# A change to a kernel

A Trainium2 kernel in raw Bass. Each change is traced through the code before it is run; then its result is given, and at the end why.

## The inputs

From the reference program:

~~~python
kernel_name = 'mk_xattn_ffn_d4_seqx_r4_b090d6'
~~~

The reference program's inputs, by name, type and shape:

~~~text
x: float32 [2, 1024, 256]
ctx_1024: float32 [2, 77, 256]
fside_Bx16xSxS2_0: float32 [2, 16, 1024, 77]
mask_Bx1xS2_ik0: int32 [2, 1, 77]
mask_Bx1xSxS2_bf0: bool [2, 1, 1024, 77]
L0_xattn_Wq: float32 [1024, 256]
L0_xattn_bq: float32 [1024]
L0_xattn_Wk: float32 [1024, 256]
L0_xattn_bk: float32 [1024]
L0_xattn_Wv: float32 [1024, 256]
L0_xattn_bv: float32 [1024]
L0_xattn_Wo: float32 [256, 1024]
L0_xattn_bo: float32 [256]
L0_ffn_W_in: float32 [256, 1024]
L0_ffn_b_in: float32 [1024]
L0_ffn_W_out: float32 [1024, 256]
L0_ffn_b_out: float32 [256]
L1_xattn_Wq: float32 [256, 256]
L1_xattn_Wk: float32 [256, 256]
L1_xattn_Wv: float32 [256, 256]
L1_xattn_Wo: float32 [256, 256]
L1_xattn_W1: float32 [1024, 256]
L1_xattn_b1: float32 [1024]
L1_xattn_W2: float32 [256, 1024]
L1_xattn_b2: float32 [256]
L1_xattn_g1: float32 [256]
L1_xattn_be1: float32 [256]
L1_xattn_g2: float32 [256]
L1_xattn_be2: float32 [256]
L1_ffn_ln1_g: float32 [256]
L1_ffn_ln1_b: float32 [256]
L1_ffn_w_qkv: float32 [256, 768]
L1_ffn_b_qkv: float32 [768]
L1_ffn_w_o: float32 [256, 256]
L1_ffn_b_o: float32 [256]
L1_ffn_ln2_g: float32 [256]
L1_ffn_ln2_b: float32 [256]
L1_ffn_gate_w: float32 [256, 8]
L1_ffn_gate_b: float32 [8]
L1_ffn_W1: float32 [8, 256, 1024]
L1_ffn_b1: float32 [8, 1024]
L1_ffn_W2: float32 [8, 1024, 256]
L1_ffn_b2: float32 [8, 256]
L2_ffn_Wg: float32 [256, 8]
L2_ffn_bg: float32 [8]
L2_ffn_W1: float32 [8, 256, 1024]
L2_ffn_b1: float32 [8, 1024]
L2_ffn_W2: float32 [8, 1024, 256]
L2_ffn_b2: float32 [8, 256]
L3_xattn_wq: float32 [256, 256]
L3_xattn_bq: float32 [256]
L3_xattn_wk: float32 [256, 256]
L3_xattn_bk: float32 [256]
L3_xattn_wv: float32 [256, 256]
L3_xattn_bv: float32 [256]
L3_xattn_wo: float32 [256, 256]
L3_xattn_bo: float32 [256]
L3_ffn_Wr: float32 [256, 8]
L3_ffn_br: float32 [8]
L3_ffn_W1: float32 [8, 256, 1024]
L3_ffn_W2: float32 [8, 1024, 256]
~~~

## The kernel

This version passes the check below. Parts that the changes do not touch are left out, as marked.

~~~python
from contextlib import ExitStack
import concourse.bass as bass
from concourse import mybir
ALU = mybir.AluOpType
ACT = mybir.ActivationFunctionType
F32 = mybir.dt.float32
BF16 = mybir.dt.bfloat16
I32 = mybir.dt.int32
U8 = mybir.dt.uint8
AX = mybir.AxisListType.X
P = 128
BATCH, SEQ, D = 2, 1024, 256
TOK = BATCH * SEQ
NT = TOK // P
KD = D // P
KEYS = 77
HEADS, DK = 16, 16
FF = 1024
FB = FF // P
EXPERTS = 8
CH = 512
# ... lines 22 to 28 stand in the diff
        self.nc, self.dram = nc, dram
        sb = lambda name, shape, dt=F32: ctx.enter_context(nc.sbuf_tensor(name, shape, dt))
        self.x = sb("x_resid", [P, NT, D])
        self.xn = sb("x_norm", [P, NT, D])
        self.xnT = sb("x_normT", [P, KD, TOK])
        self.ctxT = sb("ctxT_sb", [P, KD, BATCH * KEYS])
# ... lines 35 to 41 stand in the diff
        self.taken += 1
        return s
    def stage(self, ctx):
        self.side, self.taken = 1 - self.side, 0
        self.nc.gpsimd.sem_clear(SEM_RANGES[self.side])
        return ctx.enter_context(self.nc.Block())
def bcast(ap, n):
    return ap.unsqueeze(0).broadcast_to([n] + list(ap.shape))
def load_inputs(core):
    nc, dram = core.nc, core.dram
# ... lines 52 to 66 stand in the diff
def layer_norm(core, name, src, dst, dstT=None, gainT=None, shiftT=None, gain=None, shift=None, absmax=None):
    nc = core.nc
    with ExitStack() as ctx:
        sb = lambda n, shape, dt=F32: ctx.enter_context(nc.sbuf_tensor(f"{name}_{n}", shape, dt))
        sem = lambda n: core.semaphore(ctx, f"{name}_{n}")
        stats, moments = sb("stats", [P, NT, 6]), sb("moments", [P, NT, 2])
        std, rstd = sb("std", [P, NT]), sb("rstd", [P, NT])
        stats_done, moments_done, std_done, rstd_done = sem("stats"), sem("moments"), sem("std"), sem("rstd")
        tile_normed, transposed, evacuated, gains_in = sem("normed"), sem("transposed"), sem("evac"), sem("gains")
        affine_done = sem("affine")
        if gainT is not None:
            gT, sT = sb("gainT", [P, KD]), sb("shiftT", [P, KD])
        if gain is not None:
            g_bc, s_bc = sb("gain", [P, D]), sb("shift", [P, D])
        block = core.stage(ctx)
        @block.sync
        def _(sp):
            if gainT is not None:
                sp.dma_start(gT[:], gainT).then_inc(gains_in, 16)
                sp.dma_start(sT[:], shiftT).then_inc(gains_in, 16)
                sp.wait_ge(gains_in, 32)
            if gain is not None:
                sp.dma_start(g_bc[:], bcast(gain, P)).then_inc(gains_in, 16)
                sp.dma_start(s_bc[:], bcast(shift, P)).then_inc(gains_in, 16)
                sp.wait_ge(gains_in, 32)
# ... lines 92 to 140 left out
            def _(pe):
                for g in range(NCH):
                    pe.wait_ge(tile_normed, 4 * g + 4)
                    for k in range(KD):
                        for j in range(4):
                            mm = pe.transpose(core.ps[:, 2 * g + k, j * P:(j + 1) * P],
                                              dst[:, 4 * g + j, k * P:(k + 1) * P], core.ident[:])
                        mm.then_inc(transposed, 1)
# ... lines 149 to 153 left out
        block = core.stage(ctx)
        @block.tensor
        def _(pe):
            for g in range(NCH):
                for k in range(KD):
                    for j in range(4):
                        mm = pe.transpose(core.ps[:, 2 * g + k, j * P:(j + 1) * P],
                                          src[:, 4 * g + j, k * P:(k + 1) * P], core.ident[:])
                    mm.then_inc(transposed, 1)
        @block.vector
        def _(dve):
            for g in range(NCH):
                dve.wait_ge(transposed, 2 * g + 2)
                dve.tensor_copy(dstT[:, 1, g * CH:(g + 1) * CH], core.ps[:, 2 * g + 1, :]).then_inc(evacuated, 1)
        @block.scalar
        def _(act):
            for g in range(NCH):
                act.wait_ge(transposed, 2 * g + 1)
                act.copy(dstT[:, 0, g * CH:(g + 1) * CH], core.ps[:, 2 * g, :]).then_inc(evacuated, 1)
def query_softmax_attention(core):
    nc, dram, ps = core.nc, core.dram, core.ps
    W = BATCH * KEYS
    SCALE = 64 ** -0.5
    with ExitStack() as ctx:
        sb = lambda n, shape, dt=F32: ctx.enter_context(nc.sbuf_tensor(f"a0_{n}", shape, dt))
        sem = lambda n: core.semaphore(ctx, f"a0_{n}")
# ... lines 180 to 184 left out
        gT = sb("gT", [P, KD, W])
# ... lines 186 to 190 left out
        loaded, kv_mm, k_sb, v_sb, g_mm, g_sb = sem("loaded"), sem("kv_mm"), sem("k_sb"), sem("v_sb"), sem("g_mm"), sem("g_sb")
        s_mm, chain, bias_ready, exp_done, v_ready, y_mm, y_sb = (
            sem("s_mm"), sem("chain"), sem("bias"), sem("exp"), sem("v"), sem("y_mm"), sem("y_sb"))
        block = core.stage(ctx)
        @block.sync
        def _(sp):
            for dst, key, pat in ((wkT, "L0_WkT", "(k p) f -> p k f"), (wvT, "L0_WvT", "(k p) f -> p k f"),
                                  (wq, "L0_Wq", "(f p) d -> p f d"), (woT, "L0_WoT", "(f p) d -> p f d")):
                sp.dma_start(dst[:], dram[key].rearrange(pat, p=P)).then_inc(loaded, 16)
            for dst, key in ((bq, "L0_bq"), (bk, "L0_bk"), (bv, "L0_bv")):
                sp.dma_start(dst[:], dram[key]).then_inc(loaded, 16)
            sp.dma_start(bo[:], bcast(dram["L0_bo"], P)).then_inc(loaded, 16)
            sp.wait_ge(loaded, 128)
# ... lines 204 to 257 left out
            def link(ins):
                count[0] += 1
                ins.then_inc(chain, 1)
                dve.wait_ge(chain, count[0])
# ... lines 262 to 290 left out
    nc, dram, ps = core.nc, core.dram, core.ps
    with ExitStack() as ctx:
        sb = lambda n, shape, dt=F32: ctx.enter_context(nc.sbuf_tensor(f"q_{n}", shape, dt))
        sem = lambda n: core.semaphore(ctx, f"q_{n}")
# ... lines 295 to 302 left out
        loaded, chain, wq_done, wT_mm, wT_sb, xq_done = sem("loaded"), sem("chain"), sem("wq"), sem("wT_mm"), sem("wT_sb"), sem("xq")
        xT_mm, xT_sb, h_mm, h_sb, xred, hred, hmax_done, hq_done, y_mm, y_sb, scales_done = (
            sem("xT_mm"), sem("xT_sb"), sem("h_mm"), sem("h_sb"), sem("xred"), sem("hred"), sem("hmax"),
            sem("hq"), sem("y_mm"), sem("y_sb"), sem("scales"))
        block = core.stage(ctx)
        @block.sync
        def _(sp):
            sp.dma_start(w_inT[:], dram["L0_WinT"].rearrange("(f p) d -> p f d", p=P)).then_inc(loaded, 16)
            sp.dma_start(w_out[:], dram["L0_Wout"].rearrange("(f p) d -> p f d", p=P)).then_inc(loaded, 16)
            sp.dma_start(b_in[:], dram["L0_bin"]).then_inc(loaded, 16)
            sp.dma_start(b_out[:], bcast(dram["L0_bout"], P)).then_inc(loaded, 16)
            sp.wait_ge(loaded, 64)
        @block.gpsimd
        def _(pool):
            pool.partition_all_reduce(xs[:, 0:1], xmax[:, 0:1], P, bass.bass_isa.ReduceOp.max).then_inc(xred, 1)
            pool.wait_ge(hmax_done, FB * NCH + 1)
            pool.partition_all_reduce(hs[:, 0:1], hmax[:, 0:1], P, bass.bass_isa.ReduceOp.max).then_inc(hred, 1)
# ... lines 320 to 322 left out
            def link(ins):
                count[0] += 1
                ins.then_inc(chain, 1)
                dve.wait_ge(chain, count[0])
# ... lines 327 to 411 left out
        def _(act):
            act.wait_ge(scales_done, 1)
            act.wait_ge(loaded, 64)
            for n in range(FB * NCH):
                c, f = n // FB, n % FB
                act.wait_ge(h_mm, n + 1)
                act.activation(hid[:, f, c * CH:(c + 1) * CH], ps[:, n % 4, :], ACT.Gelu, bias=b_in[:, f:f + 1],
                               scale=scale[:, f:f + 1]).then_inc(h_sb, 1)
def headed_cross_attention(core, name, wqT, wkT, wvT, woT, out, bias=None, mask=None, bq=None, bk=None, bv=None):
    nc, dram, ps = core.nc, core.dram, core.ps
    W = BATCH * KEYS
    HW = 4 * KEYS
    with ExitStack() as ctx:
        sb = lambda n, shape, dt=F32: ctx.enter_context(nc.sbuf_tensor(f"{name}_{n}", shape, dt))
        sem = lambda n: core.semaphore(ctx, f"{name}_{n}")
# ... lines 427 to 434 left out
        rs, on, oT = sb("rs", [P, 2, HEADS]), sb("on", [P, 2, D]), sb("oT", [P, 2, KD, P])
# ... lines 436 to 441 left out
        loaded, bias_in = sem("loaded"), [sem(f"bias{i}") for i in range(3)]
        q_mm, q_sb, kv_mm, k_sb, kbd_done, v_sb, ones_done, limit_done = (
            sem("q_mm"), sem("q_sb"), sem("kv_mm"), sem("k_sb"), sem("kbd"), sem("v_sb"), sem("ones"), sem("limit"))
        s_mm, s_sb, chain, s_ready, exp_done, pT_mm, pT_sb, o_mm, o_sb, oT_mm, oT_sb, y_mm, y_sb = (
            sem(x) for x in ("s_mm", "s_sb", "chain", "s_ready", "exp", "pT_mm", "pT_sb", "o_mm", "o_sb", "oT_mm", "oT_sb", "y_mm", "y_sb"))
        loads = 5 + (3 if bq is not None else 0) + (1 if mask is not None else 0)
        block = core.stage(ctx)
# ... lines 449 to 466 left out
        def _(pool):
            pool.memset(vh[:, :, :, DK:DK + 1], 1.0).then_inc(ones_done, 1)
        @block.vector
        def _(dve):
            count = [0]
            def link(ins):
                count[0] += 1
                ins.then_inc(chain, 1)
                dve.wait_ge(chain, count[0])
# ... lines 476 to 497 left out
            def scores(t):
# ... lines 499 to 504 left out
                if bias is not None:
                    dve.wait_ge(bias_in[t % 3], 16 * (t // 3 + 1))
                    ins = dve.tensor_tensor(si, raw, bt[:, t % 3, :, :].rearrange("p (c h) k -> p c h k", c=4), ALU.add)
                else:
                    ins = dve.tensor_tensor(si, raw, bt[:, t, :].unsqueeze(1).unsqueeze(1).broadcast_to([P, 4, 4, KEYS]), ALU.min)
# ... lines 510 to 609 left out
def plain_cross_attention(core):
    nc, dram, ps = core.nc, core.dram, core.ps
    with ExitStack() as ctx:
        sb = lambda n, shape, dt=F32: ctx.enter_context(nc.sbuf_tensor(f"a2_{n}", shape, dt))
        sem = lambda n: core.semaphore(ctx, f"a2_{n}")
        ctx_sb = sb("ctx", [KEYS, BATCH, D])
# ... lines 616 to 619 left out
        loaded, s_mm, chain, s_ready, exp_done, rs_done, pT_mm, pT_sb, y_mm, y_sb = (
            sem(x) for x in ("loaded", "s_mm", "chain", "s_ready", "exp", "rs", "pT_mm", "pT_sb", "y_mm", "y_sb"))
        block = core.stage(ctx)
        PER = 4
        @block.sync
        def _(sp):
            sp.dma_start(ctx_sb[:], dram["ctx"].rearrange("b k d -> k b d")).then_inc(loaded, 16)
            sp.dma_start(mi[:], bcast(dram["mask_ik"], P)).then_inc(loaded, 16)
            sp.wait_ge(loaded, 32)
        @block.tensor
        def _(pe):
# ... lines 631 to 642 left out
            for t in range(NT):
                pe.wait_ge(pT_sb, t // 4 + 1)
                if t >= 4:
                    pe.wait_ge(y_sb, t - 3)
                pe.matmul(ps[:, t % 4, 0:D], pT[:, t, :], ctx_sb[:, t // 8, :], start=True, stop=True).then_inc(y_mm, 1)
        @block.scalar
        def _(act):
            for t in range(NT):
                act.wait_ge(s_ready, t // 8 + 1)
                act.activation(p[:, t, :], s[:, t, :], ACT.Exp, accum_out=sums[:, t:t + 1]).then_inc(exp_done, 1)
            for g in range(NT // 4):
                act.wait_ge(pT_mm, g + 1)
                act.copy(pT[:, 4 * g:4 * g + 4, :], ps[0:KEYS, 4 + g, :].rearrange("p (t n) -> p t n", n=P)).then_inc(pT_sb, 1)
        @block.vector
        def _(dve):
            count = [0]
            def link(ins):
                count[0] += 1
                ins.then_inc(chain, 1)
                dve.wait_ge(chain, count[0])
            dve.wait_ge(loaded, 32)
            link(dve.tensor_scalar(mf[:], mi[:], NEG, None, ALU.mult))
            for b in range(BATCH):
                dve.wait_ge(s_mm, 2 * b + 2)
                sb_ = s[:, 8 * b:8 * b + 8, :]
                for c in range(2):
                    link(dve.scalar_tensor_tensor(s[:, 8 * b + 4 * c:8 * b + 4 * c + 4, :],
                                                  ps[:, 2 * b + c, 0:PER * KEYS].rearrange("p (t k) -> p t k", k=KEYS),
                                                  D ** -0.5, mf[:, b, :].unsqueeze(1).broadcast_to([P, 4, KEYS]), ALU.mult, ALU.add))
                link(dve.tensor_reduce(mx[:, 8 * b:8 * b + 8], sb_, AX, ALU.max))
                dve.tensor_tensor(sb_, sb_, mx[:, 8 * b:8 * b + 8].unsqueeze(2).broadcast_to([P, 8, KEYS]), ALU.subtract).then_inc(s_ready, 1)
            dve.wait_ge(exp_done, NT)
            link(dve.reciprocal(rs[:], sums[:]))
            for t in range(NT):
# ... lines 677 to 683 stand in the diff
        sem = lambda n: core.semaphore(ctx, f"{name}_{n}")
        wg_sb, bg_sb, b2_sb = sb("wg", [P, KD, EXPERTS]), sb("bg", [P, EXPERTS]), sb("b2", [EXPERTS, D])
# ... lines 686 to 695 stand in the diff
        @block.sync
        def _(sp):
            sp.dma_start(wg_sb[:], wg.rearrange("(k p) e -> p k e", p=P)).then_inc(loaded, 16)
            sp.dma_start(bg_sb[:], bcast(bg, P)).then_inc(loaded, 16)
# ... lines 700 to 706 stand in the diff
            for t in range(NT):
                for k in range(KD):
# ... lines 709 to 716 stand in the diff
                mm.then_inc(wT_mm, 1)
                pe.wait_ge(wT_sb, 1)
                for t in range(NT):
                    if t >= 2:
                        pe.wait_ge(y_sb, t - 1)
                    pe.matmul(ps[:, 6 + t % 2, 0:D], ewT[:, t, :], b2_sb[:], start=True, stop=True).then_inc(y_mm, 1)
        @block.scalar
        def _(act):
            act.wait_ge(act_in, 1)
            if kind == "top2":
                act.activation(e2[:], m2[:], ACT.Exp).then_inc(act_out, 1)
            else:
                act.activation(t1[:], lg[:], ACT.Sigmoid).then_inc(act_out, 1)
        @block.vector
        def _(dve):
            count = [0]
            def link(ins):
                count[0] += 1
                ins.then_inc(chain, 1)
                dve.wait_ge(chain, count[0])
# ... lines 737 to 742 left out
            dve.wait_ge(loaded, 16 * loads)
# ... lines 744 to 746 left out
            if kind == "top2":
                first_best(lg, m1, t1)
                link(dve.scalar_tensor_tensor(lg[:], t1[:], -3e38, lg[:], ALU.mult, ALU.add))
                first_best(lg, m2, t2)
                dve.tensor_tensor(m2[:], m2[:], m1[:], ALU.subtract).then_inc(act_in, 1)
                dve.wait_ge(act_out, 1)
# ... lines 753 to 761 stand in the diff
                dve.scalar_tensor_tensor(w8[:], t1[:], 0.5, t1[:], ALU.is_gt, ALU.mult).then_inc(w_done, 1)
            else:
# ... lines 764 to 772 stand in the diff
                for t in range(NT):
                    dve.wait_ge(y_mm, t + 1)
                    dve.tensor_tensor(acc[:, t, :], acc[:, t, :], ps[:, 6 + t % 2, 0:D], ALU.add).then_inc(y_sb, 1)
def feed_forward(core, name, experts, w1, b1, w2, func, acc, ew=None):
    nc, dram, ps = core.nc, core.dram, core.ps
    with ExitStack() as ctx:
        sb = lambda n, shape, dt=F32: ctx.enter_context(nc.sbuf_tensor(f"{name}_{n}", shape, dt))
        sem = lambda n: core.semaphore(ctx, f"{name}_{n}")
        B = min(2, experts)
        w1_sb = [sb(f"w1_{u}", [P, KD, FF]) for u in range(B)]
        w2_sb = [sb(f"w2_{u}", [P, FB, D]) for u in range(B)]
        b1_sb = [sb(f"b1_{u}", [P, FB]) for u in range(B)]
        hid = sb("hid", [P, FB, CH])
        w_in = [sem(f"w_in{u}") for u in range(B)]
        w_free, h_mm, h_sb, y_mm, y_sb = sem("w_free"), sem("h_mm"), sem("h_sb"), sem("y_mm"), sem("y_sb")
        HB, YB = 4, 4
        LOADS = 48 if b1 is not None else 32
        block = core.stage(ctx)
        @block.sync
        def _(sp):
            with sp.Fori(0, experts // B) as i:
                for u in range(B):
                    e = i * B + u
                    sp.wait_ge(w_free, e + 1)
                    sp.dma_start(w1_sb[u][:], w1[bass.ds(e, 1)].rearrange("e (k p) f -> p (e k) f", p=P)).then_inc(w_in[u], 16)
                    sp.dma_start(w2_sb[u][:], w2[bass.ds(e, 1)].rearrange("e (f p) d -> p (e f) d", p=P)).then_inc(w_in[u], 16)
                    if b1 is not None:
                        sp.dma_start(b1_sb[u][:], b1[:, bass.ds(e, 1), :].rearrange("p e f -> p (e f)")).then_inc(w_in[u], 16)
        @block.tensor
        def _(pe):
            pe.sem_inc(w_free, B)
            with pe.Fori(0, experts // B) as i:
                for u in range(B):
                    e = i * B + u
                    pe.wait_ge(w_in[u], LOADS * i + LOADS)
                    for c in range(NCH):
# ... lines 809 to 815 left out
                        for t in range(4):
                            pe.wait_ge(y_sb, e * NT + (4 * c + t + 1))
# ... lines 818 to 820 left out
                            mm.then_inc(y_mm, 1)
                    pe.wait_ge(y_mm, e * NT + NT)
                    pe.sem_inc(w_free, 1)
        @block.scalar
        def _(act):
            act.sem_inc(h_sb, HB)
            with act.Fori(0, experts // B) as i:
                for u in range(B):
                    e = i * B + u
                    act.wait_ge(w_in[u], LOADS * i + LOADS)
                    for c in range(NCH):
                        for f in range(FB):
                            act.wait_ge(h_mm, e * (NCH * FB) + (c * FB + f + 1))
                            bias = b1_sb[u][:, f:f + 1] if b1 is not None else 0.0
                            act.activation(hid[:, f, :], ps[:, f % HB, :], func, bias=bias).then_inc(h_sb, 1)
        @block.vector
        def _(dve):
            dve.sem_inc(y_sb, YB)
            with dve.Fori(0, experts // B) as i:
                for u in range(B):
                    e = i * B + u
                    for t in range(NT):
                        dve.wait_ge(y_mm, e * NT + (t + 1))
                        y = ps[:, HB + t % 4, 0:D]
                        if ew is not None:
                            ins = dve.scalar_tensor_tensor(acc[:, t, :], y, ew[:, bass.ds(e, 1), t], acc[:, t, :], ALU.mult, ALU.add)
# ... lines 847 to 852 stand in the diff
def self_attention(core, acc):
    nc, dram, ps = core.nc, core.dram, core.ps
    KT = SEQ // P
    NP = BATCH * HEADS // 2
    with ExitStack() as ctx:
        sb = lambda n, shape, dt=F32: ctx.enter_context(nc.sbuf_tensor(f"sa_{n}", shape, dt))
        sem = lambda n: core.semaphore(ctx, f"sa_{n}")
# ... lines 860 to 862 left out
        on = sb("on", [P, NT, D])
        with ExitStack() as c2:
            sb2 = lambda n, shape, dt=F32: c2.enter_context(nc.sbuf_tensor(f"sp_{n}", shape, dt))
            sem2 = lambda n: core.semaphore(c2, f"sp_{n}")
# ... lines 867 to 871 left out
            loaded, mm_done, q_sb, chain, split, stored, v_mm, v_sb, ones = (
                sem2("loaded"), sem2("mm"), sem2("q_sb"), sem2("chain"), sem2("split"), [sem2("stored0"), sem2("stored1")], sem2("v_mm"), sem2("v_sb"), sem2("ones"))
# ... lines 874 to 907 left out
            def _(pool):
                pool.memset(vh[:, :, :, DK:DK + 1], 1.0).then_inc(ones, 1)
            @block.scalar
            def _(act):
                act.wait_ge(loaded, 48)
                for n in range(NQ):
                    j = n // NCH
                    act.wait_ge(mm_done, n + 1)
                    if n >= 2:
                        act.wait_ge(split, n - 1)
                    act.activation(q32[:, n % 2, :], ps[:, n % 4, :], ACT.Identity, bias=bqk[:, j:j + 1]).then_inc(q_sb, 1)
# ... lines 919 to 921 left out
                def link(ins):
                    count[0] += 1
                    ins.then_inc(chain, 1)
                    dve.wait_ge(chain, count[0])
# ... lines 926 to 939 left out
        with ExitStack() as c3:
# ... lines 941 to 958 left out
            def _(sp):
                def load_stack(s, u):
                    b, hp = s // (HEADS // 2), s % (HEADS // 2)
                    rows = lambda w_, i: parts[w_, i, hp * 2 * DK:(hp + 1) * 2 * DK, b * SEQ:(b + 1) * SEQ].rearrange("(h p) n -> p h n", p=DK)
# ... lines 963 to 977 left out
            def _(pool):
                for u in range(2):
                    pool.memset(ks[u][SR:SR + PARTS, :, :], 1.0).then_inc(ones_in, 1)
# ... lines 981 to 1049 left out
            def _(dve):
                count = [0]
                def link(ins):
                    count[0] += 1
                    ins.then_inc(chain, 1)
                    dve.wait_ge(chain, count[0])
# ... lines 1056 to 1075 left out
                def finish(s):
# ... lines 1077 to 1080 left out
                    for h in range(2):
                        dst = on[:, b * KT:(b + 1) * KT, (2 * hp + h) * DK:(2 * hp + h + 1) * DK].rearrange("p (g j) d -> p j g d", g=2)
                        ins = dve.tensor_tensor(dst, o[:, :, 2 * h:2 * h + 2, 0:DK],
# ... lines 1084 to 1095 left out
def token_projection(core, name, w, b, acc):
    nc, ps = core.nc, core.ps
    with ExitStack() as ctx:
        w_sb = ctx.enter_context(nc.sbuf_tensor(f"{name}_w", [P, KD, D], F32))
        b_sb = ctx.enter_context(nc.sbuf_tensor(f"{name}_b", [P, D], F32))
        loaded, bias_done, y_mm, y_sb = (core.semaphore(ctx, f"{name}_{n}") for n in ("loaded", "bias", "y_mm", "y_sb"))
        block = core.stage(ctx)
        @block.sync
        def _(sp):
            sp.dma_start(w_sb[:], w.rearrange("(k p) d -> p k d", p=P)).then_inc(loaded, 16)
            sp.dma_start(b_sb[:], bcast(b, P)).then_inc(loaded, 16)
            sp.wait_ge(loaded, 32)
        @block.tensor
        def _(pe):
            pe.wait_ge(loaded, 32)
            for t in range(NT):
                if t >= 4:
                    pe.wait_ge(y_sb, t - 3)
                for k in range(KD):
                    mm = pe.matmul(ps[:, t % 4, 0:D], core.xnT[:, k, t * P:(t + 1) * P], w_sb[:, k, :], start=(k == 0), stop=(k == KD - 1))
                mm.then_inc(y_mm, 1)
        @block.vector
        def _(dve):
            dve.wait_ge(loaded, 32)
            dve.tensor_tensor(acc[:], acc[:], b_sb[:].unsqueeze(1).broadcast_to([P, NT, D]), ALU.add).then_inc(bias_done, 1)
            dve.wait_ge(bias_done, 1)
            for t in range(NT):
                dve.wait_ge(y_mm, t + 1)
                dve.tensor_tensor(acc[:, t, :], acc[:, t, :], ps[:, t % 4, 0:D], ALU.add).then_inc(y_sb, 1)
def add_to(core, name, dst, src, row=None):
# ... lines 1126 to 1131 left out
        loaded = core.semaphore(ctx, f"{name}_loaded")
        block = core.stage(ctx)
        @block.sync
        def _(sp):
            if row is not None:
                sp.dma_start(row_sb[:], bcast(row, P)).then_inc(loaded, 16)
                sp.wait_ge(loaded, 16)
        @block.vector
        def _(dve):
            if row is not None:
                dve.wait_ge(loaded, 16)
            dve.tensor_tensor(dst[:], dst[:], src if row is not None else src[:], ALU.add).then_inc(done, 1)
def store_output(core):
    nc = core.nc
    with ExitStack() as ctx:
        stored = core.semaphore(ctx, "out_stored")
        block = core.stage(ctx)
        @block.sync
        def _(sp):
            sp.dma_start(core.dram["out"].rearrange("b (t p) d -> p (b t) d", p=P), core.x[:]).then_inc(stored, 16)
            sp.wait_ge(stored, 16)
def program(nc, dram, stages=range(1, 9)):
    with ExitStack() as ctx:
        core = Core(nc, ctx, dram)
        x, xn, xnT = core.x, core.xn, core.xnT
# ... lines 1157 to 1160 left out
        if 2 in stages:
            with nc.sbuf_tensor("xmax", [P, 1], F32) as xmax:
                layer_norm(core, "n1", x, xn, absmax=xmax)
                quantised_ffn(core, xmax)
        if 3 in stages:
            layer_norm(core, "n2", x, xn, xnT)
            headed_cross_attention(core, "a1", dram["L1_WqT"], dram["L1_WkT"], dram["L1_WvT"], dram["L1_WoT"], xn, bias=dram["bias"])
            with nc.sbuf_tensor("l1_h", [P, NT, D], F32) as h:
                layer_norm(core, "n3", xn, h, xnT, gainT=dram["L1_g1"], shiftT=dram["L1_be1"])
            add_to(core, "b2", xn, None, row=dram["L1_b2"])
            feed_forward(core, "f1", 1, dram["L1_W1T"], dram["L1_b1"], dram["L1_W2T"], ACT.Gelu, xn)
            layer_norm(core, "n4", xn, xn, gain=dram["L1_g2"], shift=dram["L1_be2"])
            add_to(core, "r1", x, xn)
        if 4 in stages:
            layer_norm(core, "n5", x, xn)
# ... lines 1176 to 1187 stand in the diff
        if 6 in stages:
            layer_norm(core, "n9", x, xn, xnT)
            with nc.sbuf_tensor("ew2", [P, EXPERTS, NT], F32) as ew:
                expert_weights(core, "g2", "threshold", dram["L2_Wg"], dram["L2_bg"], ew, dram["L2_b2"], x)
                feed_forward(core, "m2", EXPERTS, dram["L2_W1"], dram["L2_b1"], dram["L2_W2"], ACT.Relu, x, ew)
        if 7 in stages:
            layer_norm(core, "n10", x, xn, xnT)
            add_to(core, "bo3", x, None, row=dram["L3_bo"])
# ... lines 1196 to 1205 stand in the diff
    g = lambda n: np.asarray(inputs[n])
    t = lambda n: np.ascontiguousarray(np.swapaxes(np.asarray(inputs[n]), -1, -2))
    a = {}
    a["x"] = g("x")
    a["ctx"] = g("ctx_1024")
    a["ctxT"] = np.ascontiguousarray(g("ctx_1024").reshape(BATCH * KEYS, D).T)
# ... lines 1212 to 1240 left out
        a[n] = a[n].reshape(-1, P).T
    for n in ("L1_b1", "L1f_b1", "L2_b1"):
        a[n] = a[n].reshape(-1, FB, P).transpose(2, 0, 1)
    return {k: np.ascontiguousarray(v) for k, v in a.items()}
def constants():
    import numpy as np
# ... lines 1247 to 1255 stand in the diff
    import concourse.bacc as _bacc
    from concourse import mybir as _mybir
    from concourse.bass_utils import run_bass_kernel_spmd as _run
    nc = _bacc.Bacc("TRN2", target_bir_lowering=False, num_devices=1)
    arrays = {**laid_out(inputs), **constants()}
    dram = {n: nc.dram_tensor(n, a.shape, _mybir.dt.from_np(a.dtype), kind="ExternalInput").ap() for n, a in arrays.items()}
# ... lines 1262 to 1266 left out
~~~

## The check

Each version is built for the chip and then run in the instruction-level simulator with its race detector on. The run must end, and the outputs must be finite and agree with the reference within bounds. A version can fail by a data race, a semaphore race, a deadlock, NaN or inf, wrong values, a read of memory that it has not written, or a refusal by the build. The simulator fills memory that was never written with NaN and refuses most reads of bytes that still belong to an earlier tile.

## Change 1, to the kernel above

~~~diff
--- before.py
+++ after.py
@@ -22,7 +22,8 @@
 NCH = TOK // CH
 EPS = 1e-5
 NEG = -1e9
-SEM_RANGES = (range(140, 190), range(190, 240))
+SEM_RANGES = (range(130, 175), range(175, 220))
+LONG_SEMS = 220
 ROUND = 12582912.0
 class Core:
     def __init__(self, nc, ctx, dram):
@@ -35,7 +36,10 @@
         self.ident = sb("ident", [P, P])
         self.ident_bf = sb("ident_bf", [P, P], BF16)
         self.ps = ctx.enter_context(nc.psum_tensor("banks", [P, 8, CH], F32))
-        self.side, self.taken = 0, 0
+        self.side, self.taken, self.long = 0, 0, LONG_SEMS
+    def lasting_semaphore(self, name):
+        self.long += 1
+        return self.nc.alloc_semaphore(name=name, num=self.long - 1)
     def semaphore(self, ctx, name):
         s = self.nc.alloc_semaphore(name=name, num=SEM_RANGES[self.side][self.taken])
         ctx.callback(self.nc.release_semaphore, s)
@@ -52,15 +56,22 @@
     with ExitStack() as ctx:
         loaded = core.semaphore(ctx, "in_loaded")
         ident_ready = core.semaphore(ctx, "in_ident")
+        zeros_ready, zeroed = core.semaphore(ctx, "in_zeros"), core.semaphore(ctx, "in_zeroed")
         block = core.stage(ctx)
         @block.sync
         def _(sp):
             sp.dma_start(core.x[:], dram["x"].rearrange("b (t p) d -> p (b t) d", p=P)).then_inc(loaded, 16)
             sp.dma_start(core.ident[:], dram["identity"]).then_inc(loaded, 16)
             sp.dma_start(core.ctxT[:], dram["ctxT"].rearrange("(k p) n -> p k n", p=P)).then_inc(loaded, 16)
+            sp.wait_ge(zeros_ready, 1)
+            all_rows = dram["scratch_rows"].rearrange("(n p) d -> p n d", p=P)
+            for n in range(0, all_rows.shape[1], 8):
+                sp.dma_start(all_rows[:, n:n + 8, :], core.xn[:, 0:8, :]).then_inc(zeroed, 16)
+            sp.wait_ge(zeroed, 16 * (all_rows.shape[1] // 8))
             sp.wait_ge(loaded, 48)
         @block.vector
         def _(dve):
+            dve.memset(core.xn[:, 0:8, :], 0.0).then_inc(zeros_ready, 1)
             dve.wait_ge(loaded, 48)
             dve.tensor_copy(core.ident_bf[:], core.ident[:]).then_inc(ident_ready, 1)
             dve.wait_ge(ident_ready, 1)
@@ -677,7 +688,15 @@
                 dve.wait_ge(y_mm, t + 1)
                 dve.scalar_tensor_tensor(core.x[:, t, :], ps[:, t % 4, 0:D], rs[:, t:t + 1], core.x[:, t, :],
                                          ALU.mult, ALU.add).then_inc(y_sb, 1)
-def expert_weights(core, name, kind, wg, bg, ew, b2, acc):
+class Routing:
+    def __init__(self, core, ctx, name, choices):
+        sb = lambda n, shape, dt=F32: ctx.enter_context(core.nc.sbuf_tensor(f"{name}_{n}", shape, dt))
+        self.choices = choices
+        self.slots = choices * NT + EXPERTS
+        self.place = sb("place", [P, choices, NT], I32)
+        self.weight = sb("weight", [P, choices, NT])
+        self.expert = sb("expert", [1, self.slots], I32)
+def expert_weights(core, name, kind, wg, bg, ew, b2, acc, routing=None):
     nc, dram, ps = core.nc, core.dram, core.ps
     with ExitStack() as ctx:
         sb = lambda n, shape, dt=F32: ctx.enter_context(nc.sbuf_tensor(f"{name}_{n}", shape, dt))
@@ -686,10 +705,24 @@
         rank = sb("rank", [P, EXPERTS])
         lg, t1, t2 = (sb(n, [P, NT, EXPERTS]) for n in ("lg", "t1", "t2"))
         m1, m2, r1, e2 = (sb(n, [P, NT]) for n in ("m1", "m2", "r1", "e2"))
-        w8, ewT = sb("w8", [P, NT, EXPERTS]), sb("ewT", [EXPERTS, NT, P])
+        w8 = sb("w8", [P, NT, EXPERTS])
+        if b2 is not None:
+            ewT = sb("ewT", [EXPERTS, NT, P])
+        if routing is not None:
+            before = sb("before", [P, P])
+            ones = sb("ones", [P, P])
+            chosen = sb("chosen", [P, NT, EXPERTS])
+            base = sb("base", [P, NT + 1, EXPERTS])
+            cum = [sb(f"cum{i}", [P, EXPERTS]) for i in range(2)]
+            start = sb("start", [P, EXPERTS])
+            pf = sb("pf", [P, NT])
+            slot_ids = sb("slot_ids", [1, routing.slots])
+            past = sb("past", [1, routing.slots, EXPERTS])
+            ef = sb("ef", [1, routing.slots])
+            chosen_done, rank_mm, place_done, rows_out = sem("chosen"), sem("rank_mm"), sem("place"), core.lasting_semaphore(f"{name}_rows_out")
         loaded, g_mm, chain, act_in, act_out, w_done, wT_mm, wT_sb, y_mm, y_sb = (
             sem(x) for x in ("loaded", "g_mm", "chain", "act_in", "act_out", "w", "wT_mm", "wT_sb", "y_mm", "y_sb"))
-        loads = 3 + (b2 is not None)
+        loads = 3 + (b2 is not None) + 2 * (routing is not None)
         block = core.stage(ctx)
         per_token = lambda v: v[:].unsqueeze(2).broadcast_to([P, NT, EXPERTS])
         per_expert = lambda v: v[:].unsqueeze(1).broadcast_to([P, NT, EXPERTS])
@@ -700,7 +733,20 @@
             sp.dma_start(rank[:], bcast(dram["rank"], P)).then_inc(loaded, 16)
             if b2 is not None:
                 sp.dma_start(b2_sb[:], b2).then_inc(loaded, 16)
+            if routing is not None:
+                sp.dma_start(before[:], dram["before"]).then_inc(loaded, 16)
+                sp.dma_start(slot_ids[:], dram["slot_ids"][0:routing.slots].unsqueeze(0)).then_inc(loaded, 16)
             sp.wait_ge(loaded, 16 * loads)
+        if routing is not None:
+            @block.gpsimd
+            def _(pool):
+                pool.memset(ones[:], 1.0).then_inc(chosen_done, 1)
+                for k in range(routing.choices):
+                    pool.wait_ge(place_done, k + 1)
+                    for t in range(NT):
+                        pool.indirect_dma_start(dram["scratch_rows"], bass.IndirectOffsetOnAxis(ap=routing.place[:, k, t:t + 1], axis=0),
+                                                core.xn[:, t, :], None, bounds_check=(routing.slots - 1) * P + P - 1).then_inc(rows_out, 16)
+                pool.wait_ge(rows_out, 16 * routing.choices * NT)
         @block.tensor
         def _(pe):
             pe.wait_ge(loaded, 16 * loads)
@@ -709,8 +755,13 @@
                     mm = pe.matmul(ps[:, 0, t * EXPERTS:(t + 1) * EXPERTS], core.xnT[:, k, t * P:(t + 1) * P], wg_sb[:, k, :],
                                    start=(k == 0), stop=(k == KD - 1))
             mm.then_inc(g_mm, 1)
+            if routing is not None:
+                pe.wait_ge(chosen_done, 2)
+                pe.matmul(ps[:, 5, 0:NT * EXPERTS], before[:], chosen[:].rearrange("p t e -> p (t e)"), start=True, stop=True)
+                pe.matmul(ps[:, 5, NT * EXPERTS:2 * NT * EXPERTS], ones[:], chosen[:].rearrange("p t e -> p (t e)"),
+                          start=True, stop=True).then_inc(rank_mm, 1)
             if b2 is not None:
-                pe.wait_ge(w_done, 2)
+                pe.wait_ge(w_done, 1)
                 for g in range(NT // 4):
                     for j in range(4):
                         mm = pe.transpose(ps[0:EXPERTS, 1 + g, j * P:(j + 1) * P], w8[:, 4 * g + j, :], core.ident[:])
@@ -753,9 +804,13 @@
                 link(dve.tensor_scalar(m1[:], e2[:], 1.0, None, ALU.add))
                 link(dve.reciprocal(m1[:], m1[:]))
                 link(dve.tensor_tensor(m2[:], e2[:], m1[:], ALU.mult))
-                link(dve.tensor_tensor(t1[:], t1[:], per_token(m1), ALU.mult))
-                link(dve.tensor_tensor(t2[:], t2[:], per_token(m2), ALU.mult))
-                dve.tensor_tensor(w8[:], t1[:], t2[:], ALU.add).then_inc(w_done, 1)
+                link(dve.tensor_tensor(chosen[:], t1[:], per_token(m1), ALU.mult))
+                link(dve.tensor_tensor(lg[:], t2[:], per_token(m2), ALU.mult))
+                dve.tensor_tensor(w8[:], chosen[:], lg[:], ALU.add).then_inc(w_done, 1)
+                link(dve.tensor_copy(routing.weight[:, 0, :], m1[:]))
+                link(dve.tensor_copy(routing.weight[:, 1, :], m2[:]))
+                dve.wait_ge(w_done, 1)
+                dve.tensor_tensor(chosen[:], t1[:], t2[:], ALU.add).then_inc(chosen_done, 1)
             elif kind == "threshold":
                 dve.sem_inc(act_in, 1)
                 dve.wait_ge(act_out, 1)
@@ -764,9 +819,39 @@
                 dve.sem_inc(act_in, 1)
                 dve.wait_ge(act_out, 1)
                 first_best(t1, m1, t2)
-                dve.tensor_tensor(w8[:], t2[:], per_token(m1), ALU.mult).then_inc(w_done, 1)
-            dve.wait_ge(w_done, 1)
-            dve.tensor_copy(ew[:].rearrange("p e t -> p t e"), w8[:]).then_inc(w_done, 1)
+                link(dve.tensor_copy(routing.weight[:, 0, :], m1[:]))
+                dve.tensor_copy(chosen[:], t2[:]).then_inc(chosen_done, 1)
+            if routing is not None:
+                link(dve.memset(base[:, 0, :], 0.0))
+                dve.wait_ge(rank_mm, 1)
+                counts = ps[:, 5, :].rearrange("p (i t e) -> p i t e", i=4, e=EXPERTS)
+                for t in range(NT):
+                    link(dve.tensor_tensor(base[:, t + 1, :], base[:, t, :], counts[:, 1, t, :], ALU.add))
+                link(dve.tensor_scalar(cum[0][:], base[:, NT, :], 1.0 / P, (P - 1) / P - 0.5 + 0.5 / P, ALU.mult, ALU.add))
+                link(dve.tensor_scalar(cum[0][:], cum[0][:], ROUND, ROUND, ALU.add, ALU.subtract))
+                link(dve.tensor_copy(start[:], cum[0][:]))
+                for i, n in enumerate((1, 2, 4)):
+                    a, b = cum[i % 2], cum[1 - i % 2]
+                    link(dve.tensor_copy(b[:, 0:n], a[:, 0:n]))
+                    link(dve.tensor_tensor(b[:, n:], a[:, n:], a[:, 0:EXPERTS - n], ALU.add))
+                ends = cum[1]
+                link(dve.tensor_tensor(start[:], ends[:], start[:], ALU.subtract))
+                link(dve.tensor_scalar(start[:], start[:], float(P), None, ALU.mult))
+                link(dve.tensor_tensor(base[:, 0:NT, :], base[:, 0:NT, :], counts[:, 0], ALU.add))
+                link(dve.tensor_tensor(base[:, 0:NT, :], base[:, 0:NT, :], per_expert(start), ALU.add))
+                for k, onehot in enumerate((t1, t2) if kind == "top2" else (t2,)):
+                    link(dve.tensor_tensor(onehot[:], onehot[:], base[:, 0:NT, :], ALU.mult))
+                    link(dve.tensor_reduce(pf[:], onehot[:], AX, ALU.add))
+                    dve.tensor_copy(routing.place[:, k, :], pf[:]).then_inc(place_done, 1)
+                    dve.wait_ge(place_done, k + 1)
+                link(dve.tensor_tensor(past[:], ends[0:1, :].unsqueeze(1).broadcast_to([1, routing.slots, EXPERTS]),
+                                       slot_ids[:].unsqueeze(2).broadcast_to([1, routing.slots, EXPERTS]), ALU.is_le))
+                link(dve.tensor_reduce(ef[:], past[:], AX, ALU.add))
+                link(dve.tensor_scalar(ef[:], ef[:], EXPERTS - 1.0, None, ALU.min))
+                link(dve.tensor_copy(routing.expert[:], ef[:]))
+            else:
+                dve.wait_ge(w_done, 1)
+                dve.tensor_copy(ew[:].rearrange("p e t -> p t e"), w8[:]).then_inc(w_done, 1)
             if b2 is not None:
                 dve.wait_ge(wT_mm, 1)
                 dve.tensor_copy(ewT[:].rearrange("e (g t) p -> e g (t p)", g=4), ps[0:EXPERTS, 1:5, :]).then_inc(wT_sb, 1)
@@ -847,6 +932,167 @@
                         else:
                             ins = dve.tensor_tensor(acc[:, t, :], acc[:, t, :], y, ALU.add)
                         ins.then_inc(y_sb, 1)
+def load_experts(core, ctx, name, w1, b1, w2):
+    nc = core.nc
+    sb = lambda n, shape: ctx.enter_context(nc.sbuf_tensor(f"{name}_{n}", shape, F32))
+    w1_sb, w2_sb = sb("w1", [P, EXPERTS, KD, FF]), sb("w2", [P, EXPERTS, FB, D])
+    b1_sb = sb("b1", [P, EXPERTS, FB]) if b1 is not None else None
+    arrived = core.lasting_semaphore(f"{name}_experts_in")
+    for e in range(EXPERTS):
+        nc.sync.dma_start(w1_sb[:, e, :, :], w1[e].rearrange("(k p) f -> p k f", p=P)).then_inc(arrived, 16)
+        nc.sync.dma_start(w2_sb[:, e, :, :], w2[e].rearrange("(f p) d -> p f d", p=P)).then_inc(arrived, 16)
+    if b1 is not None:
+        nc.sync.dma_start(b1_sb[:], b1).then_inc(arrived, 16)
+    return w1_sb, b1_sb, w2_sb, arrived, 16 * (2 * EXPERTS + (b1 is not None))
+def routed_feed_forward(core, name, experts, routing, func, acc, gT=None, sT=None):
+    nc, dram, ps = core.nc, core.dram, core.ps
+    w1_sb, b1_sb, w2_sb, experts_in, experts_all = experts
+    S = routing.slots
+    with ExitStack() as ctx:
+        sb = lambda n, shape, dt=F32: ctx.enter_context(nc.sbuf_tensor(f"{name}_{n}", shape, dt))
+        sem = lambda n: core.semaphore(ctx, f"{name}_{n}")
+        rows, rowsT = sb("rows", [P, 2, D]), sb("rowsT", [P, 2, KD, P])
+        h, hT = sb("h", [P, FF]), sb("hT", [P, FB, P])
+        y = sb("y", [P, 2, D])
+        bias = sb("bias", [P, FB])
+        if gT is not None:
+            g_sb, s_sb = sb("gT", [P, KD]), sb("sT", [P, KD])
+        rows_in, y_out = [sem("rows_in0"), sem("rows_in1")], [sem("y_out0"), sem("y_out1")]
+        loaded, rT_mm, rT_sb, h_mm, h_sb, hT_mm, hT_sb, y_mm, y_sb, bias_in = (
+            sem(n) for n in ("loaded", "rT_mm", "rT_sb", "h_mm", "h_sb", "hT_mm", "hT_sb", "y_mm", "y_sb", "bias"))
+        block = core.stage(ctx)
+        R_BANK, H_BANK, HT_BANK, Y_BANK = 0, 1, 3, 5
+        def each_tile(eng, step):
+            with eng.Fori(0, S // 2) as i:
+                for u in range(2):
+                    step(i * 2 + u, u)
+        @block.sync
+        def _(sp):
+            if gT is not None:
+                sp.dma_start(g_sb[:], gT).then_inc(loaded, 16)
+                sp.dma_start(s_sb[:], sT).then_inc(loaded, 16)
+                sp.wait_ge(loaded, 32)
+            def load(s, u):
+                sp.wait_ge(rT_mm, s + 1)
+                sp.dma_start(rows[:, u, :], dram["scratch_rows"].rearrange("(s p) d -> p s d", p=P)[:, bass.ds(s, 1), :]
+                             .rearrange("p s d -> p (s d)")).then_inc(rows_in[u], 16)
+            each_tile(sp, load)
+        @block.tensor
+        def _(pe):
+            expert_of = {}
+            def transpose_rows(s, u):
+                pe.wait_ge(rows_in[u], (s // 2) * 16 + 16 if isinstance(s, int) else (s - u) * 8 + 16)
+                pe.wait_ge(rT_sb, s + 1)
+                for k in range(KD):
+                    mm = pe.transpose(ps[:, R_BANK, k * P:(k + 1) * P], rows[:, u, k * P:(k + 1) * P], core.ident[:])
+                mm.then_inc(rT_mm, 1)
+            def first(s, u):
+                pe.wait_ge(rT_sb, s + 2)
+                pe.wait_ge(h_sb, s * 2 + 2)
+                e = pe.value_load(routing.expert[0:1, bass.ds(s, 1)], min_val=0, max_val=EXPERTS - 1)
+                for c in range(2):
+                    for k in range(KD):
+                        mm = pe.matmul(ps[:, H_BANK + c, :], rowsT[:, u, k, :], w1_sb[:, bass.ds(e, 1), k, c * CH:(c + 1) * CH],
+                                       start=(k == 0), stop=(k == KD - 1))
+                    mm.then_inc(h_mm, 1)
+            def turn(s, u):
+                for c in range(2):
+                    pe.wait_ge(h_sb, s * 2 + (c + 3))
+                    for j in range(4):
+                        f = 4 * c + j
+                        mm = pe.transpose(ps[:, HT_BANK + c, j * P:(j + 1) * P], h[:, f * P:(f + 1) * P], core.ident[:])
+                    mm.then_inc(hT_mm, 1)
+            def second(s, u):
+                pe.wait_ge(hT_sb, s * 2 + 3)
+                pe.wait_ge(y_sb, s + 2)
+                e = pe.value_load(routing.expert[0:1, bass.ds(s, 1)], min_val=0, max_val=EXPERTS - 1)
+                for f in range(FB):
+                    mm = pe.matmul(ps[:, Y_BANK, 0:D], hT[:, f, :], w2_sb[:, bass.ds(e, 1), f, :], start=(f == 0), stop=(f == FB - 1))
+                mm.then_inc(y_mm, 1)
+            pe.wait_ge(experts_in, experts_all)
+            pe.sem_inc(rT_mm, 2)
+            def step(s, u):
+                transpose_rows(s, u)
+                first(s, u)
+                turn(s, u)
+                second(s, u)
+            each_tile(pe, step)
+        @block.vector
+        def _(dve):
+            if gT is not None:
+                dve.wait_ge(loaded, 32)
+            dve.sem_inc(rT_sb, 1)
+            dve.sem_inc(h_sb, 2)
+            def step(s, u):
+                dve.wait_ge(rT_mm, s + 3)
+                if gT is not None:
+                    for k in range(KD):
+                        ins = dve.tensor_scalar(rowsT[:, u, k, :], ps[:, R_BANK, k * P:(k + 1) * P], g_sb[:, k:k + 1], s_sb[:, k:k + 1],
+                                                ALU.mult, ALU.add)
+                    ins.then_inc(rT_sb, 1)
+                else:
+                    dve.tensor_copy(rowsT[:, u, :, :].rearrange("p k n -> p (k n)"), ps[:, R_BANK, 0:D]).then_inc(rT_sb, 1)
+                if b1_sb is not None:
+                    e = dve.value_load(routing.expert[0:1, bass.ds(s, 1)], min_val=0, max_val=EXPERTS - 1)
+                    dve.wait_ge(hT_sb, s * 2 + 1)
+                    dve.tensor_scalar(bias[:], b1_sb[:, bass.ds(e, 1), :].rearrange("p e f -> p (e f)"), 0.0, None, ALU.add).then_inc(bias_in, 1)
+                for c in range(2):
+                    dve.wait_ge(h_mm, s * 2 + (c + 1))
+                    dve.tensor_copy(h[:, c * CH:(c + 1) * CH], ps[:, H_BANK + c, :]).then_inc(h_sb, 1)
+            each_tile(dve, step)
+        @block.scalar
+        def _(act):
+            act.sem_inc(y_sb, 2)
+            for u in range(2):
+                act.sem_inc(y_out[u], 16)
+            act.sem_inc(hT_sb, 1)
+            def step(s, u):
+                if b1_sb is not None:
+                    act.wait_ge(bias_in, s + 1)
+                for c in range(2):
+                    act.wait_ge(hT_mm, s * 2 + (c + 1))
+                    if b1_sb is not None:
+                        for j in range(4):
+                            f = 4 * c + j
+                            ins = act.activation(hT[:, f, :], ps[:, HT_BANK + c, j * P:(j + 1) * P], func, bias=bias[:, f:f + 1])
+                    else:
+                        ins = act.activation(hT[:, 4 * c:4 * c + 4, :].rearrange("p f n -> p (f n)"), ps[:, HT_BANK + c, :], func)
+                    ins.then_inc(hT_sb, 1)
+                act.wait_ge(y_mm, s + 1)
+                act.wait_ge(y_out[u], (s - u) * 8 + 16)
+                act.copy(y[:, u, :], ps[:, Y_BANK, 0:D]).then_inc(y_sb, 1)
+                act.wait_ge(y_sb, s + 3)
+                act.dma_start(dram["scratch_results"].rearrange("(s p) d -> p s d", p=P)[:, bass.ds(s, 1), :]
+                              .rearrange("p s d -> p (s d)"), y[:, u, :]).then_inc(y_out[u], 16)
+            each_tile(act, step)
+            for u in range(2):
+                act.wait_ge(y_out[u], 16 * (S // 2) + 16)
+    with ExitStack() as ctx:
+        sb = lambda n, shape, dt=F32: ctx.enter_context(nc.sbuf_tensor(f"{name}c_{n}", shape, dt))
+        R = 4
+        res = sb("res", [P, R, D])
+        res_in, added = [core.lasting_semaphore(f"{name}_res_in{i}") for i in range(R)], core.semaphore(ctx, f"{name}_added")
+        block = core.stage(ctx)
+        @block.gpsimd
+        def _(pool):
+            for t in range(NT):
+                for k in range(routing.choices):
+                    n = t * routing.choices + k
+                    if n >= R:
+                        pool.wait_ge(added, n - R + 1)
+                    pool.indirect_dma_start(res[:, n % R, :], None, dram["scratch_results"][0:S * P, :],
+                                            bass.IndirectOffsetOnAxis(ap=routing.place[:, k, t:t + 1], axis=0),
+                                            bounds_check=S * P - 1).then_inc(res_in[n % R], 16)
+        @block.vector
+        def _(dve):
+            for t in range(NT):
+                for k in range(routing.choices):
+                    n = t * routing.choices + k
+                    dve.wait_ge(res_in[n % R], 16 * (n // R + 1))
+                    if k:
+                        dve.wait_ge(added, n)
+                    dve.scalar_tensor_tensor(acc[:, t, :], res[:, n % R, :], routing.weight[:, k, t:t + 1], acc[:, t, :],
+                                             ALU.mult, ALU.add).then_inc(added, 1)
 PARTS = 3
 PROD = ((0, 0), (0, 1), (1, 0), (1, 1), (0, 2), (2, 0))
 SR = len(PROD) * DK
@@ -1176,12 +1422,13 @@
             with nc.sbuf_tensor("l1f_h", [P, NT, D], F32) as h:
                 layer_norm(core, "n6", xn, h, xnT, gainT=dram["L1f_ln1_g"], shiftT=dram["L1f_ln1_b"])
             self_attention(core, xn)
-            with nc.sbuf_tensor("l1f_h2", [P, NT, D], F32) as h:
-                layer_norm(core, "n7", xn, h, xnT, gainT=dram["L1f_ln2_g"], shiftT=dram["L1f_ln2_b"])
-            add_to(core, "r2", x, xn)
-            with nc.sbuf_tensor("ew1", [P, EXPERTS, NT], F32) as ew:
-                expert_weights(core, "g1", "top2", dram["L1f_gate_w"], dram["L1f_gate_b"], ew, dram["L1f_b2"], x)
-                feed_forward(core, "m1", EXPERTS, dram["L1f_W1"], dram["L1f_b1"], dram["L1f_W2"], ACT.Relu, x, ew)
+            with ExitStack() as layer:
+                experts = load_experts(core, layer, "e1", dram["L1f_W1"], dram["L1f_b1"], dram["L1f_W2"])
+                routing = Routing(core, layer, "r1", 2)
+                add_to(core, "r2", x, xn)
+                layer_norm(core, "n7", xn, xn, xnT, gainT=dram["L1f_ln2_g"], shiftT=dram["L1f_ln2_b"])
+                expert_weights(core, "g1", "top2", dram["L1f_gate_w"], dram["L1f_gate_b"], None, dram["L1f_b2"], x, routing)
+                routed_feed_forward(core, "m1", experts, routing, ACT.Relu, x, dram["L1f_ln2_g"], dram["L1f_ln2_b"])
         if 5 in stages:
             layer_norm(core, "n8", x, xn, xnT)
             plain_cross_attention(core)
@@ -1196,10 +1443,12 @@
             headed_cross_attention(core, "a3", dram["L3_wq"], dram["L3_wk"], dram["L3_wv"], dram["L3_wo"], x, mask=dram["mask_bf"],
                                    bq=dram["L3_bq"], bk=dram["L3_bk"], bv=dram["L3_bv"])
         if 8 in stages:
-            layer_norm(core, "n11", x, xn, xnT)
-            with nc.sbuf_tensor("ew3", [P, EXPERTS, NT], F32) as ew:
-                expert_weights(core, "g3", "top1", dram["L3_Wr"], dram["L3_br"], ew, None, x)
-                feed_forward(core, "m3", EXPERTS, dram["L3_W1"], None, dram["L3_W2"], ACT.Gelu, x, ew)
+            with ExitStack() as layer:
+                experts = load_experts(core, layer, "e3", dram["L3_W1"], None, dram["L3_W2"])
+                routing = Routing(core, layer, "r3", 1)
+                layer_norm(core, "n11", x, xn, xnT)
+                expert_weights(core, "g3", "top1", dram["L3_Wr"], dram["L3_br"], None, None, x, routing)
+                routed_feed_forward(core, "m3", experts, routing, ACT.Gelu, x)
         store_output(core)
 def laid_out(inputs):
     import numpy as np
@@ -1247,9 +1496,13 @@
     return {
         "identity": np.eye(P, dtype=np.float32),
         "head_of": (np.arange(P)[:, None] // DK == np.arange(8)[None]).astype(np.float32),
+        "before": np.triu(np.ones((P, P), np.float32), 1),
+        "slot_ids": np.arange(2 * NT + EXPERTS, dtype=np.float32),
         "rank": np.arange(EXPERTS, 0, -1).astype(np.float32),
     }
 def scratch(nc, dram):
+    dram["scratch_rows"] = nc.dram_tensor("scratch_rows", ((2 * NT + EXPERTS) * P, D), F32).ap()
+    dram["scratch_results"] = nc.dram_tensor("scratch_results", ((2 * NT + EXPERTS) * P, D), F32).ap()
     dram["scratch_parts"] = nc.dram_tensor("scratch_parts", (2, PARTS, D, TOK), BF16).ap()
     dram["scratch_max"] = nc.dram_tensor("scratch_max", (PARTS, BATCH * HEADS // 2, 2, SEQ), BF16).ap()
 def kernel(**inputs):
~~~

### Trace

1. The diff in order.
- `SEM_RANGES` becomes 130-174 and 175-219; lasting semaphores start at 220.
- `load_inputs` zeroes `scratch_rows` from `xn[:, 0:8, :]`, using `zeros_ready` and `zeroed`.
- `Routing` holds `place`, `weight`, `expert`.
- `expert_weights` gains `before`, `ones`, `chosen`, `base`, `cum`, bank 5 counts and a Pool scatter. The PE wait on `w_done` drops from 2 to 1, and the `ew` copy moves to the else branch.
- `load_experts` issues weight DMAs outside a block.
- `routed_feed_forward` uses banks 0 to 5 and then a gather through `res`.
- Stages 4 and 8 use these; constants and two DRAM scratch tensors are added.

2. Semaphore numbers. Lasting ones are `e1` 1, `g1` 1, `m1` 4, and the same for stage 8: 12 in all, 220 to 231. `stage` never clears them. None is reused, so starting values are not stale. Each range holds 45. The largest printed stage, `headed_cross_attention`, takes 4 + 8 + 13 = 25; the second half of self attention has its list left out. The routed block takes 14. Nothing printed overflows.

3. Zeroing. `memset(...).then_inc(zeros_ready, 1)` precedes the SP reads. `scratch_rows` is (32 + 8) * 128 rows, so `all_rows` has 40 in dim 1: DMAs at n = 0, 8, 16, 24, 32, wait 80. All 40 tiles are written, so rows that no token fills are finite later. In stage 8 they are zeros or old rows, also finite, and no token's place names them.

4. Space in stage 4, in bytes. Core: 3 * 16384 + 1232 + 512 + 256 = 51152. Experts: 65536 + 65536 + 256. Routing: 416. Sum 182896. `expert_weights` adds about 15.5 KB, of which `ewT` is 8192. About 198.5 KB lies under about 208 KiB, and the margin is above 5 KiB. The routed block needs about 14.5 KB.

5. Expert DMA. `nc.sync.dma_start` is placed after the self-attention block, whose buffers it reuses, on the same footing as the `sem_clear` between blocks. Does DVE read `b1_sb` without waiting? DVE's first wait is `rT_mm` 3; PE gives 2 by `sem_inc` only after `wait_ge(experts_in, experts_all)`, then 1 by a transpose. `experts_all` is 16 * 17 = 272 in stage 4 and 256 in stage 8, matching the issued DMAs. That read is ordered.

6. Norm order. `r2` adds `xn` to `x` first, then `n7` overwrites `xn` in place, as `n4` already does. `xn` then holds rows without gain. The routed block applies `g_sb` and `s_sb` per feature after the transpose, where features sit on partitions. The scatter therefore carries the right values.

7. `w_done`. PE reads only `w8`, so threshold 1 suffices. For "threshold" the `ew` copy is a later reader of `w8`, and nothing overwrites it. In top2, `chosen` first holds a product; `wait_ge(w_done, 1)` stands before it is overwritten with `t1 + t2`. `chosen_done` gets one from Pool's `ones` and one from DVE; waiting for 2 requires both.

8. Bank 5. Two matmuls with `start=True` write columns 0-127 and 128-255. Neither accumulates afterward, and the Trainium skill page on PSUM says a first matmul clears bits, not data, so the first result stays. `before[k, m] = 1` for k < m gives the count of earlier partitions. DVE reads after `rank_mm` 1 while PE goes on to banks 1-4 and 6-7. No bank is shared.

9. Places. The rounding offset is 127/128 - 0.5 + 1/256 = 0.49609375. Totals 0, 1, 128, 129 give 0.496, 0.504, 1.496, 1.504, rounding to 0, 1, 1, 2: a ceiling. Cumulative steps 1, 2, 4 run cum0 to cum1, to cum0, to cum1, and `ends = cum[1]` is right. Used tiles are at most 32 + 7 = 39 under 40, or 16 + 7 = 23 under 24. `t1` is altered only after `rank_mm`, which follows the reading of it. `pf` is rewritten only after `wait_ge(place_done, k + 1)`.

10. Scatter. 32 or 16 indirect DMAs write unique rows, and Pool waits for the full `rows_out`. Could unordered writes to one DRAM tensor count as overlap? The actual rows are disjoint; only a detector that takes the whole tensor as the target would object, and that behaviour is not printed.

11. Routed loop, s = 0, 1, 2. SP waits `rT_mm` 1, 2, 3; with the initial 2, row slot 0 is reloaded after transpose 0. PE waits `rows_in` 16, 16, 32 and `rT_sb` 1, 2, 3; bank 0 is free each time. `first` waits `h_sb` 2, 4, 6, so banks 1 and 2 are evacuated. `turn` waits 3 and 4 at s = 0. Banks 3 and 4 are free because `second(s-1)` waited `hT_sb` 2s + 1. `second` waits `y_sb` 2, 3, 4: bank 5 is free.

12. Other sides. DVE's bias write waits `hT_sb` 2s + 1, all activations of s-1. ACT's `hT` overwrite follows its `y_mm` wait for s-1. The `h` overwrite waits for `h_mm` of s, issued after the turn of s-1; the Trainium skill page on TensorE says matmuls complete in program order. `y[u]` waits `y_out` 16, 16, 32. The last trip, s = 39, needs `y_out[1]` 16 * 19 + 16 = 320, from the initial 16 plus 19 DMAs. The final wait, 336, is reachable. No cycle appears.

13. `y_out` gets `sem_inc` 16 before any DMA. The Trainium skill page on DMA asks that a DMA semaphore be 0 at first DMA use. The counts are consistent and ACT itself orders the two, but this remains a deviation. Whether anything in the check enforces it is not shown.

14. Operands. `w1_sb[:, bass.ds(e, 1), k, ...]` is [128, 1, 512] against an output of [128, 512]: 512 elements each, in one bank. Dim 0 stays the partition. A strict shape comparison could refuse this; nothing printed shows one.

15. Gather. `res` slot n % 4 is refilled after `added` n - 3, meaning op n-4 finished. DVE waits 16 * (n // 4 + 1). For k = 1, `added` n orders the accumulation into `acc`. All `scratch_results` rows up to S * 128 were written, with `y_out` waited at the end.

16. Weighing. No certain fault is found. The remaining risks are the unprinted treatment of indirect writes, the preset DMA semaphore and the extra size-1 dimension. The riskiest new access is the `rows` reload against the transposes, closed by `sp.wait_ge(rT_mm, s + 1)`. The forecast is a pass.

Verdict before the run: it passes the check (chance of passing: 69 in 100).

### Result

The version passed the check.

## Why change 1 passed

A near version failed with a semaphore race:

~~~text
SemaphoreRace: Pool (I-10809) drains, which waits for semaphore $143 m1_res_in3 to reach 640, the software DGE's count for the DMAs it queued on it, but the semaphore is at 128 after being decremented or cleared without a dma_reset: on hardware Pool is still waiting (dma_reset the semaphore before clearing it).
~~~

From that version to this one (the hunks that bear on the fault; 2 others are left out):

~~~diff
--- before.py
+++ after.py
@@ -23,5 +23,6 @@
 EPS = 1e-5
 NEG = -1e9
-SEM_RANGES = (range(140, 190), range(190, 240))
+SEM_RANGES = (range(130, 175), range(175, 220))
+LONG_SEMS = 220
 ROUND = 12582912.0
 class Core:
@@ -36,8 +37,8 @@
         self.ident_bf = sb("ident_bf", [P, P], BF16)
         self.ps = ctx.enter_context(nc.psum_tensor("banks", [P, 8, CH], F32))
-        self.side, self.taken, self.long = 0, 0, 240
-    def next_long_semaphore(self):
+        self.side, self.taken, self.long = 0, 0, LONG_SEMS
+    def lasting_semaphore(self, name):
         self.long += 1
-        return self.long - 1
+        return self.nc.alloc_semaphore(name=name, num=self.long - 1)
     def semaphore(self, ctx, name):
         s = self.nc.alloc_semaphore(name=name, num=SEM_RANGES[self.side][self.taken])
@@ -719,5 +720,5 @@
             past = sb("past", [1, routing.slots, EXPERTS])
             ef = sb("ef", [1, routing.slots])
-            chosen_done, rank_mm, place_done, rows_out = sem("chosen"), sem("rank_mm"), sem("place"), sem("rows_out")
+            chosen_done, rank_mm, place_done, rows_out = sem("chosen"), sem("rank_mm"), sem("place"), core.lasting_semaphore(f"{name}_rows_out")
         loaded, g_mm, chain, act_in, act_out, w_done, wT_mm, wT_sb, y_mm, y_sb = (
             sem(x) for x in ("loaded", "g_mm", "chain", "act_in", "act_out", "w", "wT_mm", "wT_sb", "y_mm", "y_sb"))
@@ -1071,5 +1072,5 @@
         R = 4
         res = sb("res", [P, R, D])
-        res_in, added = [core.semaphore(ctx, f"{name}_res_in{i}") for i in range(R)], core.semaphore(ctx, f"{name}_added")
+        res_in, added = [core.lasting_semaphore(f"{name}_res_in{i}") for i in range(R)], core.semaphore(ctx, f"{name}_added")
         block = core.stage(ctx)
         @block.gpsimd
~~~

The easiest place to break was the reuse of a semaphore that Pool's indirect DMAs increment. Here `rows_out` and every `res_in` come from `core.lasting_semaphore`. `num=self.long - 1` hands out 220 to 231 once each, outside both `SEM_RANGES` that `sem_clear(SEM_RANGES[self.side])` clears.

The near version took both from `core.semaphore`. `rows_out` was the fourth semaphore in `g1`, and `res_in3` the fourth in the gather stage, two stages later and so on the same side. Both therefore get number 143 when that side is 140 to 189.

The scatter queued 2 * 16 = 32 DMAs on it, 512. The gather queued 32 / 4 = 8, 128. The software DGE's count was 512 + 128 = 640, while the cleared semaphore stood at 128, exactly as the message says. That the earlier user was `g1`'s `rows_out` is likely, since the message names only `m1_res_in3`; the sums fit.

The rule comes from the message and the reuse shown: a semaphore with queued software-DGE DMAs must have a `dma_reset` before it is cleared and reused. The DMA page asks for a dedicated semaphore that is 0 at first use and is waited on in multiples of 16. The ordinary waits in the new blocks also hold by count.

On a chip. No chip run of this version is shown, and a pass in the simulator leaves that open.

The trace in hindsight. The forecast was right. Step 2 came nearest: it found 12 lasting semaphores, 220 to 231, never cleared and never reused. It treated this as a matter of stale starting values and missed the software DGE's running count, so the deciding risk was closed only by half.

Step 5 is false where it says "DVE's first wait is `rT_mm` 3": in stage 4 `gT` is given, so `dve.wait_ge(loaded, 32)` comes first. Its ordering of the `b1_sb` read stands.

The pass settles, for the check only, the doubts of step 10 (indirect writes), step 13 (preset `y_out`) and step 14 (size-1 dimension). Step 2 gave no count for the second half of self-attention, whose list is left out.

To carry over. When a change makes Pool issue DMAs on semaphores from a pool that is cleared and renumbered between stages, trace each number to its next user and check for a `dma_reset` before the clear, or a number that is never cleared or reused.
